# A change to a kernel

A Trainium2 kernel in raw Bass. Each change is traced through the code before it is run; then its result is given, and at the end why.

## The inputs

From the reference program:

~~~python
kernel_name = 'mk_flamingo_gated_d4_seqx_r8_870fe3'
~~~

The reference program's inputs, by name, type and shape:

~~~text
x: float32 [64, 128, 128]
ctx_1024: float32 [64, 120, 128]
mask_1x1xSxS2_ik1: int32 [1, 1, 128, 120]
g_xattn: float32 [4]
g_ffn: float32 [4]
L0_xattn_Wq: float32 [8, 8]
L0_xattn_Wk: float32 [8, 8]
L0_xattn_Wv: float32 [8, 8]
L0_xattn_Wo: float32 [128, 128]
L0_xattn_bo: float32 [128]
L0_ffn_rW1: float32 [64, 128]
L0_ffn_rb1: float32 [64]
L0_ffn_ln_g: float32 [64]
L0_ffn_ln_b: float32 [64]
L0_ffn_rW2: float32 [8, 64]
L0_ffn_rb2: float32 [8]
L0_ffn_qW: float32 [8, 128, 128]
L0_ffn_qb: float32 [8, 128]
L0_ffn_kW: float32 [8, 128, 128]
L0_ffn_kb: float32 [8, 128]
L0_ffn_vW: float32 [8, 128, 128]
L0_ffn_vb: float32 [8, 128]
L0_ffn_oW: float32 [8, 128, 128]
L0_ffn_ob: float32 [8, 128]
L1_xattn_W_out: float32 [128, 128]
L1_ffn_gate_w: float32 [128, 32]
L1_ffn_gate_b: float32 [32]
L1_ffn_w1: float32 [32, 128, 512]
L1_ffn_b1: float32 [32, 512]
L1_ffn_w2: float32 [32, 512, 128]
L1_ffn_b2: float32 [32, 128]
L2_xattn_Wq: float32 [128, 128]
L2_xattn_Wk: float32 [128, 128]
L2_xattn_Wv: float32 [128, 128]
L2_xattn_Wo: float32 [128, 128]
L2_ffn_gate_w: float32 [128, 8]
L2_ffn_w1: float32 [8, 128, 512]
L2_ffn_w2: float32 [8, 512, 128]
L3_xattn_w_sim: float32 [384]
L3_xattn_b_sim: float32 [1]
L3_xattn_W_qv: float32 [512, 128]
L3_xattn_b_qv: float32 [128]
L3_ffn_Win: float32 [128, 64]
L3_ffn_bin_: float32 [64]
L3_ffn_W1: float32 [64, 16]
L3_ffn_b1: float32 [64, 16]
L3_ffn_W2: float32 [64, 16]
L3_ffn_b2: float32 [64]
L3_ffn_Wout: float32 [64, 128]
L3_ffn_bout: float32 [128]
~~~

## The kernel

This version passes the check below. Parts that the changes do not touch are left out, as marked.

~~~python
from contextlib import ExitStack
import concourse.bass as bass
from concourse import mybir
F32 = mybir.dt.float32
F16 = mybir.dt.float16
BF16 = mybir.dt.bfloat16
U32 = mybir.dt.uint32
ALU = mybir.AluOpType
ACT = mybir.ActivationFunctionType
AX = mybir.AxisListType
P = 128
B = 64
S = 128
D = 128
NC = 120
T = B * S
HEADS = 16
HD = D // HEADS
# ... lines 19 to 25 left out
SETS = 4
TERMS = 3
TILE = 64
KROWS = TERMS * 2 * HD
MAXROW = KROWS
def strided(ap, offset, dims):
    return bass.AP(tensor=ap.tensor, offset=offset, ap=dims)
# ... lines 33 to 36 left out
        sb = self.sb
# ... lines 38 to 49 left out
    def sb(self, name, shape, dt=F32, ctx=None):
        return (ctx or self.ctx).enter_context(self.nc.sbuf_tensor(self.unique(name), shape, dt))
# ... lines 52 to 56 left out
    def sem(self, name, ctx):
        s = ctx.enter_context(self.nc.semaphore(name))
        self.numbers.add(s.num)
        return s
# ... lines 61 to 71 left out
        s_x, s_g, s_zero, s_ident = (core.sem(n, ctx) for n in ("li_x", "li_g", "li_zero", "li_ident"))
        s_ctx = [core.sem(f"li_ctx{i}", ctx) for i in range(2)]
        s_tr, s_out = (core.sem(n, ctx) for n in ("li_tr", "li_out"))
# ... lines 75 to 122 left out
def layernorm_transpose(nc, core, name):
# ... lines 124 to 127 left out
    N, PER = B // PARTS, steps // PARTS
    with ExitStack() as ctx:
# ... lines 130 to 135 left out
        s_st, s_ar, s_std, s_rstd, s_xn_dve, s_xn_act, s_tr, s_out = (
            core.sem(f"{name}_{n}", ctx) for n in ("st", "ar", "std", "rstd", "xn_dve", "xn_act", "tr", "out"))
        with nc.Block() as block:
            @block.vector
            def _(dve):
                def moments(part):
                    cols = bass.ds(part * N, N)
# ... lines 143 to 156 left out
                def invert(part):
                    cols = bass.ds(part * N, N)
                    dve.wait_ge(s_std, part + 1)
                    dve.reciprocal(core.rstd[:, cols], std[:, cols]).then_inc(s_rstd, 1)
                    dve.wait_ge(s_rstd, part * 5 + 1)
                    r, t = core.rstd[:, cols], tmp[1][:, cols]
                    dve.scalar_tensor_tensor(t, r, -0.5, r, ALU.mult, ALU.mult).then_inc(s_rstd, 1)
                    dve.wait_ge(s_rstd, part * 5 + 2)
                    dve.tensor_tensor(t, t, tmp[0][:, cols], ALU.mult).then_inc(s_rstd, 1)
                    dve.wait_ge(s_rstd, part * 5 + 3)
                    dve.scalar_tensor_tensor(r, t, 1.5, r, ALU.add, ALU.mult).then_inc(s_rstd, 1)
                    dve.wait_ge(s_rstd, part * 5 + 4)
                    dve.scalar_tensor_tensor(shift[:, cols], core.mean[:, cols], -1.0, r, ALU.mult,
                                             ALU.mult).then_inc(s_rstd, 1)
                    dve.wait_ge(s_rstd, part * 5 + 5)
# ... lines 172 to 201 left out
            def _(act):
                def root(part):
                    act.wait_ge(s_ar, part * 7 + 7)
                    cols = bass.ds(part * N, N)
# ... lines 206 to 210 left out
                def apply(part):
                    act.wait_ge(s_rstd, part * 5 + 5)
                    for k in range(PER):
                        g = part * PER + k
                        act.wait_ge(s_tr, g + 1)
                        for j in range(2, GB):
                            b = g * GB + j
                            ins = act.activation(xn[k % 2][:, j, :], x[:, b, :], ACT.Identity,
                                                 bias=shift[:, bass.ds(b, 1)], scale=core.rstd[:, bass.ds(b, 1)])
# ... lines 220 to 231 left out
def store_output(nc, core, out):
    with ExitStack() as ctx:
        s_st = core.sem("so_store", ctx)
# ... lines 235 to 241 left out
def head_attention(nc, core, name, wq, wk, wv, wo, scale, bias=None, mask=None, ctx_keys=True, experts=1,
                   gate=None, coef=None, sigmoid=False):
    NK = NC if ctx_keys else S
    PAIRS = B // 2
    U = B
    BUFS = 4
    LEAD = BUFS - 1
    UNROLL = 2 * BUFS
    DMAS = 2 + 4
    softmax = not sigmoid
    staged = experts > 1
    krows = KROWS + 1 if softmax and mask is None else KROWS
    x, ident = core.x, core.ident
    with ExitStack() as ctx:
        def sb(n, shape, dt=F32):
            return core.sb(f"{name}_{n}", shape, dt, ctx)
        def sem(n):
            return core.sem(f"{name}_{n}", ctx)
        w_q, w_k, w_v = sb("w_q", [D, D]), sb("w_k", [D, D]), sb("w_v", [D, D])
        w_o = sb("w_o", [P, 2, D])
        if staged:
            next_q, next_k, next_v = sb("next_q", [D, D]), sb("next_k", [D, D]), sb("next_v", [D, D])
            next_o = sb("next_o", [P, 2, D])
        else:
            next_q, next_k, next_v, next_o = w_q, w_k, w_v, w_o
        xs = [sb(f"xs{i}", [D, 2 * S]) for i in range(BUFS)]
        kvs = [sb(f"kvs{i}", [D, 2 * NC]) for i in range(BUFS)] if ctx_keys else xs
        q_half = sb("q_half", [P, 2, 2 * S], F16)
        k_half = sb("k_half", [P, 2, 2 * NK], F16)
# ... lines 271 to 289 stand in the diff
            ones_row = sb("ones_row", [1, NC], BF16)
            maxrow = [sb(f"maxrow{i}", [1, HEADS, S], BF16) for i in range(2)]
        if bias is not None:
            b_q, b_k, b_v = sb("b_q", [P, 1]), sb("b_k", [P, 1]), sb("b_v", [P, 2])
            next_bq, next_bk = (sb("next_bq", [P, 1]), sb("next_bk", [P, 1])) if staged else (b_q, b_k)
        k_dram = nc.dram_tensor(f"{name}_k_dram", (BUFS, TERMS, P, 2 * NK), F16, kind="Internal").ap()
        q_dram = nc.dram_tensor(f"{name}_q_dram", (BUFS, TERMS, P, 2 * S), F16, kind="Internal").ap()
        ps_misc = core.ps(f"{name}_ps_misc", [P, 512], ctx)
        ps_proj = core.ps(f"{name}_ps_proj", [P, 512], ctx)
# ... lines 299 to 328 stand in the diff
                self.u = e * U + k
                self.odd = j % 2
# ... lines 331 to 337 stand in the diff
            def body(e, head, last):
                def at(k, kp, j):
                    s = Slot(e, k, j, head, last)
                    s.pr, s.kp = e * PAIRS + kp, kp
                    slot(s)
# ... lines 343 to 347 left out
                for j in range(UNROLL):
                    at(U - UNROLL + j, PAIRS - BUFS + j // 2, j)
            body(0, True, experts == 1)
            if experts > 2:
                with eng.Fori(1, experts - 1) as e:
# ... lines 353 to 359 stand in the diff
        def pair_index(s):
            return s.kp + LEAD - PAIRS if isinstance(s.kp, int) and s.kp + LEAD >= PAIRS else s.kp + LEAD
        with nc.Block() as block:
            @block.sync
            def _(sp):
                for s in FREE:
                    sp.sem_inc(s, AHEAD[id(s)])
                def load_next(e):
                    sp.dma_start(next_q[:, :], wq[bass.ds(e, 1), :, :].rearrange("a i o -> (a i) o")).then_inc(s_next, 16)
                    sp.dma_start(next_k[:, :], wk[bass.ds(e, 1), :, :].rearrange("a i o -> (a i) o")).then_inc(s_next, 16)
# ... lines 370 to 393 stand in the diff
                        src = k_dram[par].rearrange("a (r h t) n -> h (a r) (t n)", h=2, t=SETS)[h]
                        sp.dma_start(kst[par][TILE * h:TILE * h + KROWS, :, :, :].rearrange("p t i k -> p (t i k)"),
# ... lines 396 to 415 stand in the diff
                pool.memset(zeros[:, :], 0.0).then_inc(s_zero, 1)
                if mask is not None:
                    pool.memset(ones_row[:, :], 1.0).then_inc(s_zero, 1)
                pool.wait_ge(s_zero, 1)
                def plain_copy(dst, src):
                    return pool.tensor_tensor(dst, src, zeros[:, 0:src.shape[1]], ALU.add)
                def copy_pair(pr, kp, par):
                    pool.wait_ge(s_pv, cnt(s_pv, pr - LEAD))
                    todo = [(xs, core.xnT, 2 * S)] + ([(kvs, core.ctxT, 2 * NC)] if ctx_keys else [])
                    for dst, src, n in todo:
                        if isinstance(kp, int):
                            plain_copy(dst[par][:, :], src[:, kp * n:(kp + 1) * n]).then_inc(s_xs, 1)
                        else:
                            pool.tensor_copy(dst[par][:, :], src[:, bass.ds(kp * n, n)]).then_inc(s_xs, 1)
                def make_half(pr, src, half, made, low):
                    pool.tensor_tensor(half[:, 0, :], src[:, :], zeros[:, 0:src.shape[1]], ALU.add).then_inc(made, 1)
# ... lines 432 to 438 left out
                def switch_qk(e):
                    pool.wait_ge(s_next, (e + 1) * NEXT)
                    plain_copy(w_q[:, :], next_q[:, :]).then_inc(s_wqk, 1)
                    plain_copy(w_k[:, :], next_k[:, :]).then_inc(s_wqk, 1)
                    plain_copy(b_q[:, :], next_bq[:, :]).then_inc(s_wqk, 1)
                    plain_copy(b_k[:, :], next_bk[:, :]).then_inc(s_wqk, 1)
                for n in range(LEAD):
                    copy_pair(n, n, n)
                if staged:
                    switch_qk(0)
# ... lines 449 to 455 stand in the diff
                        plain_copy(w_o[:, :, :].rearrange("p h d -> p (h d)"),
                                   next_o[:, :, :].rearrange("p h d -> p (h d)")).then_inc(s_wo, 1)
                    if s.scores and s.more and not s.odd:
                        copy_pair(s.pr + LEAD, pair_index(s), (s.j // 2 + LEAD) % BUFS)
                    if staged and s.at(QK_AT) and not s.last:
                        pool.wait_ge(s_qk, (s.e + 1) * PAIRS)
                        pool.wait_ge(s_qke, cnt(s_qke, (s.e + 1) * (2 * PAIRS)))
# ... lines 463 to 470 left out
            def _(pe):
# ... lines 472 to 478 left out
                def project_v(pr, par, projected):
                    pe.wait_ge(s_qke, cnt(s_qke, projected * 2))
                    for i in range(2):
                        mm = pe.matmul(ps_proj[0:NK, i * D:(i + 1) * D], kvs[par][:, i * NK:(i + 1) * NK], w_v[:, :],
                                       start=True, stop=True)
# ... lines 484 to 490 stand in the diff
                    if mask is not None:
                        for h in range(2):
                            pe.matmul(ps_s[:, 512 * h:512 * h + 4 * NK], core.ident_bf[:, :],
                                      strided(maskneg[:, :], 0, [[NC, P], [0, 4], [1, NC]]), start=True, stop=False,
# ... lines 495 to 504 stand in the diff
                                    mm.then_inc(s_score, 1)
                def score_t(u, p, par, i):
                    banks = [ps_st[(2 * p + h) % 3][0:NK, :] for h in range(2)]
                    if p == 0 and softmax:
                        pe.wait_ge(s_negd, cnt(s_negd, (u + 1) * 16))
                    pe.wait_ge(s_prob, cnt(s_prob, u * 4 + p))
                    if mask is not None:
                        for h in range(2):
                            pe.matmul(banks[h], maskneg[:, :],
                                      strided(core.ident_bf[:, :], 0, [[P, P], [0, 4], [1, P]]),
                                      start=True, stop=False, skip_group_check=True)
                    for c in range(2 * p, 2 * p + 2):
# ... lines 517 to 560 stand in the diff
                        mm = pe.matmul(ps_out, src[:, half * S:(half + 1) * S], w_o[:, half, :], start=half == 0,
# ... lines 562 to 580 stand in the diff
                for n in range(LEAD):
                    project_qk(n, n)
                def slot(s):
                    u, i, live = s.u, s.odd, s.live
                    if s.scores and not s.odd:
# ... lines 586 to 611 stand in the diff
                        project_v(s.pr, s.j // 2, s.pr + LEAD if s.more or s.kp + LEAD == PAIRS else experts * PAIRS)
                    if s.scores and s.odd and s.more:
                        if staged and s.at(QK_AT + 2):
                            pe.wait_ge(s_wqk, 4 * (s.e + 2))
                        project_qk(s.pr + LEAD, (s.j // 2 + LEAD) % BUFS)
                    if live[2]:
                        score_t(u - 2, 1, s.buf(2), i)
# ... lines 619 to 626 stand in the diff
                    act.wait_ge(s_qlo, cnt(s_qlo, pr))
                    act.wait_ge(s_klo, cnt(s_klo, pr))
                    for dst, src, b in ((q_full, ps_proj[:, 0:2 * S], 0), (k_full, ps_proj[:, 256:256 + 2 * NK], 1)):
                        if bias is not None:
                            ins = act.activation(dst[:, :], src, ACT.Identity, bias=(b_q, b_k)[b][:, 0:1])
                        else:
                            ins = act.activation(dst[:, :], src, ACT.Copy)
                        ins.then_inc(s_qke, 1)
                def take_v(pr, par):
                    act.wait_ge(s_pv, cnt(s_pv, pr + 1))
# ... lines 637 to 643 stand in the diff
                    if n == 0:
# ... lines 645 to 659 stand in the diff
                        dst = qbd[par][MAXROW:TILE + MAXROW + 1:TILE, :, :, i, :].rearrange("p t s q -> p (t s) q")
                    else:
                        dst = maxrow[i][:, :, :]
                    act.dma_start(dst, negmax[:, :]).then_inc(s_negd, 16)
                for n in range(LEAD):
                    take_qk(n)
                def slot(s):
# ... lines 667 to 684 stand in the diff
                for i in range(BUFS):
                    dve.memset(qbd[i][:, :, :, :, :], 0.0).then_inc(s_clear, 1)
                    if softmax and mask is None:
# ... lines 688 to 704 stand in the diff
                def maxima(u, p, i):
# ... lines 706 to 727 stand in the diff
                    by = gate[:, bass.ds(k * experts + e, 1)] if gate is not None else coef
                    dve.scalar_tensor_tensor(xb, ps_out, by, xb, ALU.mult, ALU.add).then_inc(s_upd, 1)
                def add_folded(e):
                    dve.wait_ge(s_fold, e + 1)
                    dve.tensor_tensor(next_o[0:1, 1, :], next_o[0:1, 1, :], ps_fold, ALU.add).then_inc(s_folded, 1)
                if staged:
# ... lines 734 to 756 stand in the diff
    lead = -(-depth // unroll) * unroll
    for i in range(lead):
        slot(i, i % unroll, lambda d, i=i: 0 <= i - d < n)
    with eng.Fori(lead // unroll, n // unroll) as it:
# ... lines 761 to 765 left out
    def __init__(self, core, name, ctx, ahead=0):
        self.sem, self.ahead = core.sem(name, ctx), ahead
# ... lines 768 to 773 left out
def project_tokens(nc, core, name, srcT, w, M, dst, bias=None):
    GB = 4
    steps = B // GB
    with ExitStack() as ctx:
        w_sb = core.sb("w_sb", [P, P], ctx=ctx)
        b_sb = core.sb("b_sb", [P, 1], ctx=ctx)
        rows = [core.sb(f"rows{i}", [P, GB * S], ctx=ctx) for i in range(2)]
# ... lines 781 to 783 left out
        s_mm, s_rows, s_tr, s_out = (Signal(core, f"{name}_{n}", ctx, a) for n, a in
                                     (("mm", 0), ("rows", 2), ("tr", 2), ("out", 2)))
# ... lines 786 to 835 left out
        s_in, s_tr, s_out = (Signal(core, f"{name}_{n}", ctx, a) for n, a in (("in", 0), ("tr", 2), ("out", 2)))
# ... lines 837 to 862 left out
def top_two(nc, core, name, logits, E, oh, w, rank=None):
    with ExitStack() as ctx:
        desc_i = core.sb("desc_i", [P, E], mybir.dt.int32, ctx)
        desc = core.sb("desc", [P, E], ctx=ctx)
        top = [core.sb(f"top{i}", [P, B], ctx=ctx) for i in range(2)]
# ... lines 868 to 873 left out
        with nc.Block() as block:
# ... lines 875 to 881 left out
            def _(dve):
                done = [0]
# ... lines 884 to 989 left out
def context_attention(nc, core, name, w_out, scale, coef, mix=None):
# ... lines 991 to 995 left out
        probs = [core.sb(f"{name}_probs{i}", [P, GB, P], ctx=ctx) for i in range(2)]
# ... lines 997 to 999 left out
        sums = [core.sb(f"{name}_sums{i}", [P, GB], ctx=ctx) for i in range(2)]
        recip = [core.sb(f"{name}_recip{i}", [P, GB], ctx=ctx) for i in range(2)]
# ... lines 1002 to 1011 left out
        ps_s, ps_t, ps_a, ps_o = ([core.ps(f"{name}_{n}{i}", [P, 512], ctx) for i in range(2)]
                                  for n in ("ps_s", "ps_t", "ps_a", "ps_o"))
        s_w, s_small, s_zero = (core.sem(f"{name}_{n}", ctx) for n in ("w", "small", "zero"))
        s_val = [core.sem(f"{name}_val{i}", ctx) for i in range(4)]
        s_query, s_score, s_max, s_exp, s_rec, s_pn, s_tr, s_pt, s_av, s_at, s_out, s_upd = (
            Signal(core, f"{name}_{n}", ctx, 4) for n in
            ("query", "score", "max", "exp", "rec", "pn", "tr", "pt", "av", "at", "out", "upd"))
# ... lines 1019 to 1190 left out
def best_token_context(nc, core, name, w_sim, w1, b_sim, hc):
    GB = 4
    steps = B // GB
    with ExitStack() as ctx:
        own = core.sb("own", [P, B, 1], ctx=ctx)
        best = core.sb("best", [P, P], ctx=ctx)
        wide = nc.dram_tensor(f"{name}_wide", (B, S), F32, kind="Internal").ap()
# ... lines 1198 to 1203 left out
            top, total, weight = (core.sb(n, [P, 1], ctx=ictx) for n in ("top", "total", "weight"))
# ... lines 1205 to 1302 left out
def dense_experts(nc, core, name, w1_dram, w2_dram, gate):
    GB, CH = 4, F2 // P
# ... lines 1305 to 1312 left out
        s_h, s_rel, s_y, s_upd = (Signal(core, f"{name}_{n}", ctx, a) for n, a in
                                  (("h", 0), ("rel", 4), ("y", 2), ("upd", 3)))
# ... lines 1315 to 1380 left out
    with nc.allow_non_contiguous_dma(reason="a few thousand words of weights, once"):
# ... lines 1382 to 1394 left out
def feature_mlps(nc, core, name, inp, coef, out):
    CHUNK, HALF = 1024, 64
    N = B * S // 2 // CHUNK
# ... lines 1398 to 1409 left out
        ps_s = [core.ps(f"ps_s{i}", [P, CHUNK], ctx) for i in range(2)]
        ps_g = core.ps("ps_g", [P, CHUNK], ctx)
        ps_o = [core.ps(f"ps_o{i}", [P, 4 * D], ctx) for i in range(2)]
        s_diag, s_prep, s_bias, s_s, s_hid, s_byd, s_byp, s_gsb, s_out, s_upd, s_st = (
            core.sem(f"{name}_{n}", ctx) for n in
            ("diag", "prep", "bias", "s", "hid", "byd", "byp", "gsb", "out", "upd", "st"))
# ... lines 1416 to 1464 left out
                def project_out(i, q):
                    pe.wait_ge(s_gsb, i + 1)
                    pe.wait_ge(s_upd, 2 * (i * (PER // 4) + q))
                    for b in range(4):
                        cols = slice((4 * q + b) * S, (4 * q + b + 1) * S)
                        for half in range(2):
                            rows = slice(HALF * half, HALF * half + HALF)
                            mm = pe.matmul(ps_o[half][:, b * D:(b + 1) * D], g[i % 2][rows, cols], w_out[rows, :],
                                           start=True, stop=True)
                    mm.then_inc(s_out, 1)
# ... lines 1475 to 1517 left out
                def update(i, q):
                    k = i * (PER // 4) + q
                    dve.wait_ge(s_out, k + 1)
                    for half in range(2):
                        dve.wait_ge(s_bias, 2 * k + half + 1)
                        for b in range(4):
                            xb = core.x[:, batches(i, q)[half] + b, :]
                            ins = dve.scalar_tensor_tensor(xb, ps_o[half][:, b * D:(b + 1) * D], coef, xb, ALU.mult,
                                                           ALU.add)
                        ins.then_inc(s_upd, 1)
# ... lines 1528 to 1538 left out
def dispatch_tables(nc, core, inp, place, fetch, weight):
    with ExitStack() as ctx:
# ... lines 1541 to 1550 left out
        before = core.sb("before", [P, P], ctx=ctx)
        ones = core.sb("ones", [P, P], ctx=ctx)
        pos, full, row, base = (core.sb(n, [P, B], ctx=ctx) for n in ("pos", "full", "row", "base"))
        N, BANKS = B * E1, B * E1 // 512
# ... lines 1555 to 1611 left out
FILL = 8
# ... lines 1613 to 1665 left out
def expert_mlps(nc, core, name, inp, xe, ye):
    CH, FC, HALF = ROWS1 // P, F1 // P, ROWS1 // 2
    with ExitStack() as ctx:
        rows = [core.sb(f"rows{i}", [P, CH, D], ctx=ctx) for i in range(2)]
# ... lines 1670 to 1681 left out
        s_st = [core.sem(f"{name}_st{i}", ctx) for i in range(2)]
        s_tr, s_xT, s_h, s_gelu, s_y, s_out = (Signal(core, f"{name}_{n}", ctx, a) for n, a in (
            ("tr", 2), ("xT", 2), ("h", 8), ("gelu", 8), ("y", 4), ("out", 3)))
# ... lines 1685 to 1788 left out
        s_upd = Signal(core, "ga_upd", ctx, 3)
# ... lines 1790 to 1830 left out
def routed_experts(nc, core, inp):
    xe = nc.dram_tensor("f1_xe", (E1 * ROWS1, D), F32, kind="Internal").ap()
# ... lines 1833 to 1847 left out
        core = Core(nc, ctx)
        core.inp = inp
# ... lines 1850 to 1899 left out
def output_rows(np, wo, bo=None):
# ... lines 1901 to 2003 left out
~~~

## The check

Each version is built for the chip and then run in the instruction-level simulator with its race detector on. The run must end, and the outputs must be finite and agree with the reference within bounds. A version can fail by a data race, a semaphore race, a deadlock, NaN or inf, wrong values, a read of memory that it has not written, or a refusal by the build. The simulator fills memory that was never written with NaN and refuses most reads of bytes that still belong to an earlier tile. The race detector takes semaphore waits and drains, with what follows from them, as order. Queue order serves between TensorE's matmuls and transposes, except in the row-tile case below; on another engine it does not order a compute instruction's write after an earlier compute instruction's read, whatever the distance. It also counts as data races, when nothing orders them, two engines on one PSUM bank and 32-partition quadrant, reads included; two matmuls from different row tiles of one tiling mode into one bank and quadrant; and two Pool instructions in which different Q7 cores both read or both write the same 16 partitions, the cores being counted from each operand's start partition. A wait on an engine's compute instruction covers its earlier compute instructions. Most reads of SBUF or PSUM bytes last written under another tensor's name are refused, padding included.

## Change 1, to the kernel above

~~~diff
--- before.py
+++ after.py
@@ -271,19 +271,16 @@
         zeros = sb("zeros", [P, 2 * S])
         q_full, k_full = sb("q_full", [P, 2 * S]), sb("k_full", [P, 2 * NK])
         kst = [sb(f"kst{i}", [P, SETS, 2, NK], F16) for i in range(BUFS)]
-        qbd = [sb(f"qbd{i}", [P, SETS, 2, 2, S], F16) for i in range(BUFS)]
+        qbd = [sb(f"qbd{i}", [P, 2, SETS, 2, S], F16) for i in range(BUFS)]
         vpad = [[sb(f"vpad{i}{j}", [P, SETS, 4, 32]) for j in range(2)] for i in range(BUFS)]
         probs = [sb(f"probs{i}", [P, SETS, 4 * S]) for i in range(2)]
-        o_sb = [sb(f"o_sb{i}", [P, 2 * S]) for i in range(2)]
+        o_sb = [sb(f"o_sb{i}", [P, 2 * S]) for i in range(4)]
         if softmax:
             rowmax = [sb(f"rowmax{i}", [P, HEADS]) for i in range(2)]
             negmax = sb("negmax", [HEADS, S], BF16 if mask is not None else F16)
-            sums = sb("sums", [P, S])
-            recip = sb("recip", [P, S])
-            is_sum = sb("is_sum", [P, 2])
-            sum_last = sb("sum_last", [P, 32])
-            o_norm = sb("o_norm", [P, 2 * S])
-            spread = sb("spread", [P, 2, P])
+            sums = [sb(f"sums{i}", [P, S]) for i in range(2)]
+            recip = [sb(f"recip{i}", [P, S]) for i in range(2)]
+            o_norm = [sb(f"o_norm{i}", [P, 2 * S]) for i in range(2)]
         if mask is not None:
             maskraw = sb("maskraw", [P, NC], mybir.dt.int32)
             maskneg = sb("maskneg", [P, NC], BF16)
@@ -299,30 +296,33 @@
         ps_po = core.ps(f"{name}_ps_o", [P, 512], ctx)
         ps_s = core.ps(f"{name}_ps_s", [P, 1024], ctx)
         ps_st = [core.ps(f"{name}_ps_st{i}", [P, 512], ctx) for i in range(3)]
-        ps_fold, ps_mt, ps_out = ps_misc[0:1, 0:D], ps_misc[0:HEADS, 256:384], ps_misc[:, 384:512]
-        ps_o, ps_sum = ps_po[:, 0:2 * S], ps_po[:, 2 * S:4 * S]
+        ps_fold, ps_out = ps_misc[0:1, 0:D], ps_misc[:, 384:512]
+        ps_o, ps_mt = ps_po[:, 0:2 * S], ps_po[0:HEADS, 2 * S:3 * S]
         s_const, s_zero, s_clear, s_ones, s_mask = (sem(n) for n in ("const", "zero", "clear", "ones", "mask"))
-        s_next, s_wqk, s_wv, s_wo, s_fold, s_folded = (sem(n) for n in ("next", "wqk", "wv", "wo", "fold", "folded"))
+        s_next, s_next_o, s_wqk, s_wv, s_wo, s_fold, s_folded = (
+            sem(n) for n in ("next", "next_o", "wqk", "wv", "wo", "fold", "folded"))
         s_xs, s_qk, s_qke, s_qhi, s_khi, s_qlo, s_klo, s_bounce = (
             sem(n) for n in ("xs", "qk", "qke", "qhi", "khi", "qlo", "klo", "bounce"))
         s_stack = [sem(f"stack{i}") for i in range(BUFS)]
         s_pv, s_v, s_score, s_max, s_mt, s_neg, s_negd, s_st, s_prob = (
             sem(n) for n in ("pv", "v", "score", "max", "mt", "neg", "negd", "st", "prob"))
-        s_av, s_sumc, s_o, s_rec, s_sum, s_norm, s_out, s_upd = (
-            sem(n) for n in ("av", "sumc", "o", "rec", "sum", "norm", "out", "upd"))
+        s_av, s_o, s_rec, s_mul, s_norm, s_out, s_upd = (sem(n) for n in ("av", "o", "rec", "mul", "norm", "out", "upd"))
+        s_sums = [sem(f"sums{i}") for i in range(2)]
         AHEAD = {id(s_qke): 2, id(s_qlo): 1, id(s_klo): 1, id(s_bounce): 1, id(s_pv): 4, id(s_v): 6, id(s_max): 2,
-                 id(s_mt): 2, id(s_neg): 1, id(s_negd): 1, id(s_st): 32, id(s_prob): 9, id(s_av): 8, id(s_sumc): 1,
-                 id(s_o): 1, id(s_rec): 1, id(s_sum): 1, id(s_norm): 3, id(s_out): 3, id(s_upd): 6}
-        FREE = (s_qke, s_qlo, s_klo, s_bounce, s_pv, s_v, s_max, s_mt, s_neg, s_negd, s_st, s_prob, s_av, s_sumc, s_o,
-                s_rec, s_sum, s_norm, s_out, s_upd)
+                 id(s_mt): 2, id(s_neg): 1, id(s_negd): 1, id(s_st): 32, id(s_prob): 9, id(s_av): 8,
+                 id(s_o): 4, id(s_rec): 3, id(s_norm): 4, id(s_out): 4, id(s_upd): 8}
+        FREE = (s_qke, s_qlo, s_klo, s_bounce, s_pv, s_v, s_max, s_mt, s_neg, s_negd, s_st, s_prob, s_av, s_o,
+                s_rec, s_norm, s_out, s_upd)
         def cnt(s, n):
             return n + AHEAD[id(s)]
-        CONST = 32 * softmax + 16 * (mask is not None)
-        NEXT = 16 * (4 if bias is None else 7)
-        CLEARS = 4 * BUFS if softmax and mask is None else 3 * BUFS
-        ONES = 2 + 4 * BUFS
+        CONST = 16
+        NEXT = 16 * (3 if bias is None else 5)
+        NEXT_O = 16 * (SETS + 1 if bias is None else 2 * SETS + 1)
+        CLEARS = (4 * BUFS if softmax and mask is None else 3 * BUFS) + (1 if bias is None else 2)
+        ONES = 4 * BUFS
         n_xs = 2 if ctx_keys else 1
-        FOLD_AT, QK_AT, V_AT, LOAD_AT, WO_AT = U - 8, U - 2 * LEAD - 1, U - 2, 6, 4
+        LAST = 7
+        QK_AT, V_AT, FOLD_AT, WO_AT, LOAD_AT, LOAD_O_AT = U - 2 * LEAD - 1, U - 2, U - 2, LAST - 1, 5, U - 8
         class Slot:
             def __init__(self, e, k, j, head, last, scores=True):
                 self.e, self.k, self.j, self.scores, self.last = e, k, j, scores, last
@@ -331,7 +331,7 @@
                 static = isinstance(k, int)
                 self.at = (lambda n: static and k == n)
                 self.more = not (last and static and k // 2 + LEAD >= PAIRS)
-                self.live = [((not head or not static or k >= lag) and (scores or k - U < lag)) for lag in range(6)]
+                self.live = [((not head or not static or k >= lag) and (scores or k - U < lag)) for lag in range(LAST + 1)]
             def buf(self, lag):
                 return ((self.j - lag) % UNROLL) // 2
         def steps(eng, slot):
@@ -353,7 +353,7 @@
                     body(e, False, False)
             if experts > 1:
                 body(experts - 1, False, True)
-            for j in range(5):
+            for j in range(LAST):
                 s = Slot(experts - 1, U + j, j, False, True, scores=False)
                 s.pr, s.kp = experts * PAIRS + j // 2, PAIRS + j // 2
                 slot(s)
@@ -370,24 +370,32 @@
                     if bias is not None:
                         sp.dma_start(next_bq[:, :], bias[0][bass.ds(e, 1), :].rearrange("a n -> n a")).then_inc(s_next, 16)
                         sp.dma_start(next_bk[:, :], bias[1][bass.ds(e, 1), :].rearrange("a n -> n a")).then_inc(s_next, 16)
-                        sp.dma_start(b_v[:, :], bias[2][bass.ds(e, 1), :, :].rearrange("a p h -> (a p) h")
-                                     ).then_inc(s_next, 16)
                     sp.dma_start(next_v[:, :], wv[bass.ds(e, 1), :, :].rearrange("a i o -> (a i) o")).then_inc(s_next, 16)
-                    sp.dma_start(next_o[:, :, :], wo[bass.ds(e, 1), :, :, :].rearrange("a h p n -> (a p) h n")
-                                 ).then_inc(s_next, 16)
+                def load_output_rows(e, sets):
+                    for t in sets:
+                        rows, side = (slice(HD * t, P), 0) if t < 3 else (slice(24, P), 1)
+                        src = wo[bass.ds(e, 1), side, :, :].rearrange("a (s r) n -> (a s) r n", s=4)
+                        r = HD * t if t < 3 else 24
+                        sp.dma_start(next_o[t::4, t % 2, :], src[:, r:r + HD, :]).then_inc(s_next_o, 16)
+                def load_output_bias(e):
+                    sp.dma_start(next_o[0:1, 1, :], wo[bass.ds(e, 1), 1, 0, :]).then_inc(s_next_o, 16)
+                def load_value_bias(e, sets):
+                    for t in sets:
+                        r, side = (HD * t, 0) if t < 3 else (24, 1)
+                        src = bias[2][bass.ds(e, 1), :, side].rearrange("a (s r) -> (a s) r", s=4)
+                        with nc.allow_non_contiguous_dma(reason="a few words per expert"):
+                            sp.dma_start(b_v[t::4, t % 2:t % 2 + 1], src[:, r:r + HD]).then_inc(s_next_o, 16)
                 load_next(0)
-                if softmax:
-                    sp.dma_start(spread[:, :, :], core.inp["spread"]).then_inc(s_const, 16)
-                    sp.dma_start(is_sum[:, :], core.inp["is_sum"]).then_inc(s_const, 16)
                 if mask is not None:
                     sp.dma_start(maskraw[:, :], mask).then_inc(s_const, 16)
-                def stack_pair(pr, par):
+                def write_pair(pr, par):
                     sp.wait_ge(s_qlo, cnt(s_qlo, pr + 1))
                     sp.wait_ge(s_klo, cnt(s_klo, pr + 1))
                     sp.dma_start(k_dram[par, 0:2].rearrange("a p n -> p a n"), k_half[:, :, :]).then_inc(s_bounce, 16)
                     sp.dma_start(k_dram[par, 2], k_half[:, 0, :]).then_inc(s_bounce, 16)
                     sp.dma_start(q_dram[par, 1:3].rearrange("a p n -> p a n"), q_half[:, :, :]).then_inc(s_bounce, 16)
                     sp.dma_start(q_dram[par, 0], q_half[:, 0, :]).then_inc(s_bounce, 16)
+                def stack_pair(pr, par):
                     sp.wait_ge(s_bounce, cnt(s_bounce, (pr + 1) * 64))
                     sp.wait_ge(s_st, cnt(s_st, (pr - BUFS + 1) * 8))
                     for h in range(2):
@@ -396,20 +404,44 @@
                                      src).then_inc(s_stack[par], 16)
                     for s in range(4):
                         half, row = s // 2, TILE * (s % 2)
-                        src = q_dram[par].rearrange("a (d s t) n -> s (a d) t n", s=4, t=SETS)[s]
-                        sp.dma_start(qbd[par][row + half:row + KROWS:2, :, half, :, :].rearrange("p t i q -> p t (i q)"),
+                        src = q_dram[par].rearrange("a (d s t) n -> s (a d) (t n)", s=4, t=SETS)[s]
+                        sp.dma_start(qbd[par][row + half:row + KROWS:2, half, :, :, :].rearrange("p t i q -> p (t i q)"),
                                      src).then_inc(s_stack[par], 16)
+                def move_sums(u, i, n):
+                    sp.wait_ge(s_o, cnt(s_o, u + 1))
+                    sp.wait_ge(s_rec, cnt(s_rec, u - 1))
+                    sp.dma_start(sums[i][0::2, :], o_sb[n][1::2, 0:S]).then_inc(s_sums[i], 16)
+                    sp.dma_start(sums[i][1::2, :], o_sb[n][0::2, S:2 * S]).then_inc(s_sums[i], 16)
                 sp.wait_ge(s_clear, CLEARS)
+                load_output_rows(0, range(SETS))
+                load_output_bias(0)
+                if bias is not None:
+                    load_value_bias(0, range(SETS))
                 for n in range(LEAD):
-                    stack_pair(n, n)
+                    write_pair(n, n)
+                    if n < LEAD - 1:
+                        stack_pair(n, n)
                 def slot(s):
+                    if s.live[4] and softmax:
+                        move_sums(s.u - 4, s.odd, (s.j - 4) % 4)
                     if staged and s.at(LOAD_AT) and not s.last:
                         sp.wait_ge(s_wqk, (s.e + 1) * 4)
                         sp.wait_ge(s_wv, s.e + 1)
+                        load_next(s.e + 1)
+                    if staged and s.at(LOAD_O_AT) and not s.last:
                         sp.wait_ge(s_wo, s.e + 1)
-                        load_next(s.e + 1)
+                        load_output_rows(s.e + 1, (0, 1))
+                    if staged and s.at(LOAD_O_AT + 1) and not s.last:
+                        load_output_rows(s.e + 1, (2, 3))
+                    if staged and s.at(LOAD_O_AT + 2) and not s.last:
+                        load_output_bias(s.e + 1)
+                        load_value_bias(s.e + 1, (0, 1))
+                    if staged and s.at(LOAD_O_AT + 3) and not s.last:
+                        load_value_bias(s.e + 1, (2, 3))
+                    if s.scores and not s.odd and (s.more or s.kp + LEAD == PAIRS):
+                        stack_pair(s.pr + LEAD - 1, (s.j // 2 + LEAD - 1) % BUFS)
                     if s.odd and s.scores and s.more:
-                        stack_pair(s.pr + LEAD, (s.j // 2 + LEAD) % BUFS)
+                        write_pair(s.pr + LEAD, (s.j // 2 + LEAD) % BUFS)
                 steps(sp, slot)
             @block.gpsimd
             def _(pool):
@@ -449,7 +481,17 @@
                     plain_copy(w_v[:, :], next_v[:, :]).then_inc(s_wv, 1)
                 for n in range(LEAD):
                     make_halves(n)
+                def normalise(u, i, n):
+                    pool.wait_ge(s_rec, cnt(s_rec, u + 1))
+                    pool.wait_ge(s_out, cnt(s_out, u - 1))
+                    pool.tensor_tensor(o_norm[i][:, :].rearrange("p (h q) -> p h q", h=2),
+                                       o_sb[n][:, :].rearrange("p (h q) -> p h q", h=2),
+                                       recip[i][:, :].unsqueeze(1).to_broadcast([P, 2, S]), ALU.mult).then_inc(s_mul, 1)
+                    pool.wait_ge(s_mul, u + 1)
+                    pool.memset(o_norm[i][0:1, S:2 * S], 1.0).then_inc(s_norm, 1)
                 def slot(s):
+                    if s.live[6] and softmax:
+                        normalise(s.u - 6, s.odd, (s.j - 6) % 4)
                     if staged and s.at(WO_AT) and s.scores:
                         pool.wait_ge(s_out, cnt(s_out, s.e * U))
                         pool.wait_ge(s_folded, s.e + 1)
@@ -484,7 +526,7 @@
                     mm.then_inc(s_pv, 1)
                 def transpose_maxima(u, i):
                     pe.wait_ge(s_max, cnt(s_max, (u + 1) * 2))
-                    pe.wait_ge(s_upd, cnt(s_upd, u - 4))
+                    pe.wait_ge(s_o, cnt(s_o, u - 2))
                     pe.transpose(ps_mt, rowmax[i][:, :], ident[:, :]).then_inc(s_mt, 1)
                 def score(u, p, par, i):
                     pe.wait_ge(s_max, cnt(s_max, u * 2 + p))
@@ -495,10 +537,10 @@
                                       skip_group_check=True)
                     for c in range(2 * p, 2 * p + 2):
                         for half in range(2):
-                            col = (2 * (c % 2) + half) * NK
+                            col = (2 * half + c % 2) * NK
                             for h in range(2):
                                 rows = slice(TILE * h, TILE * h + KROWS)
-                                mm = pe.matmul(ps_s[:, 512 * h + col:512 * h + col + NK], qbd[par][rows, c, half, i, :],
+                                mm = pe.matmul(ps_s[:, 512 * h + col:512 * h + col + NK], qbd[par][rows, half, c, i, :],
                                                kst[par][rows, c, i, :], start=mask is None, stop=True,
                                                skip_group_check=mask is not None)
                                 if c % 2 == 1 and half == 1:
@@ -517,44 +559,32 @@
                         cols = slice((c % 2) * 2 * S, (c % 2 + 1) * 2 * S)
                         for h in range(2):
                             rows = slice(TILE * h, TILE * h + krows)
-                            mm = pe.matmul(banks[h][:, cols], kst[par][rows, c, i, :], qbd[par][rows, c, :, i, :],
+                            mm = pe.matmul(banks[h][:, cols], kst[par][rows, c, i, :], qbd[par][rows, :, c, i, :],
                                            start=mask is None, stop=mask is None, skip_group_check=mask is not None)
                             if mask is None and c % 2 == 1:
                                 mm.then_inc(s_st, 1)
                     if mask is not None:
                         for h in range(2):
-                            pe.matmul(banks[h], ones_row[:, :], maxrow[i][:, 8 * h + 4 * p:8 * h + 4 * p + 4, :],
-                                      start=False, stop=True, skip_group_check=True).then_inc(s_st, 1)
-                def weigh(u, pair, par, i):
+                            top = maxrow[i][:, 8 * h:8 * h + 8, :].rearrange("a (s c) q -> a c s q", s=2)
+                            pe.matmul(banks[h], ones_row[:, :], top[:, 2 * p:2 * p + 2, :, :], start=False, stop=True,
+                                      skip_group_check=True).then_inc(s_st, 1)
+                def weigh(u, pair, par, i, after):
                     pe.wait_ge(s_v, cnt(s_v, (pair + 1) * 2))
                     pe.wait_ge(s_o, cnt(s_o, u))
-                    if softmax:
-                        pe.wait_ge(s_norm, cnt(s_norm, u))
+                    if after is not None:
+                        pe.wait_ge(s_neg, cnt(s_neg, after))
                     for c in range(SETS):
                         if c % 2 == 0:
                             pe.wait_ge(s_prob, cnt(s_prob, u * 4 + c + 2))
-                        cols = slice(0, S) if c < 3 else slice(S, 2 * S)
+                        cols = slice((c % 2) * S, (c % 2 + 1) * S)
                         for s in range(4):
                             part = (2 * (c % 2) + s // 2) * S
                             mm = pe.matmul(ps_o[32 * s:32 * s + 32, cols], vpad[par][i][0:NK, c, s, :],
-                                           probs[i][0:NK, 2 * (c // 2) + s % 2, part:part + S], start=c == 0, stop=c == 3,
-                                           skip_group_check=True)
-                    if softmax:
-                        for s in range(4):
-                            part = (2 + s // 2) * S
-                            mm = pe.matmul(ps_o[32 * s:32 * s + 32, 0:S], sum_last[0:NK, :],
-                                           probs[i][0:NK, 2 + s % 2, part:part + S], start=False, stop=True,
+                                           probs[i][0:NK, 2 * (c // 2) + s % 2, part:part + S], start=c < 2, stop=c >= 2,
                                            skip_group_check=True)
                     mm.then_inc(s_av, 1)
-                def spread_sums(u):
-                    pe.wait_ge(s_rec, cnt(s_rec, u + 1))
-                    pe.wait_ge(s_o, cnt(s_o, u + 1))
-                    for half in range(2):
-                        mm = pe.matmul(ps_sum[:, half * S:(half + 1) * S], spread[:, half, :], recip[:, :],
-                                       start=True, stop=True)
-                    mm.then_inc(s_sum, 1)
-                def project_out(u, i):
-                    src, ready = (o_norm, s_norm) if softmax else (o_sb[i], s_o)
+                def project_out(u, i, n):
+                    src, ready = (o_norm[i], s_norm) if softmax else (o_sb[n], s_o)
                     pe.wait_ge(ready, cnt(ready, u + 1))
                     pe.wait_ge(s_upd, cnt(s_upd, u))
                     for half in range(2):
@@ -562,19 +592,19 @@
                                        stop=half == 1)
                     mm.then_inc(s_out, 1)
                 def fold_bias(e):
-                    pe.wait_ge(s_next, (e + 1) * NEXT)
+                    pe.wait_ge(s_next_o, (e + 1) * NEXT_O)
                     for half in range(2):
                         mm = pe.matmul(ps_fold, b_v[:, half:half + 1], next_o[:, half, :], start=half == 0,
                                        stop=half == 1)
                     mm.then_inc(s_fold, 1)
                 pe.wait_ge(s_clear, CLEARS)
                 if softmax:
-                    pe.wait_ge(s_const, CONST)
                     pe.wait_ge(s_ones, ONES)
                 if mask is not None:
                     pe.wait_ge(s_zero, 2)
                     pe.wait_ge(s_mask, 1)
                 pe.wait_ge(s_next, NEXT)
+                pe.wait_ge(s_next_o, NEXT_O)
                 if staged:
                     fold_bias(0)
                     pe.wait_ge(s_wqk, 4)
@@ -586,26 +616,21 @@
                         pe.wait_ge(s_stack[s.j // 2], (s.pr - s.j // 2) * (4 * DMAS) + 16 * DMAS)
                     if live[1] and softmax:
                         transpose_maxima(u - 1, 1 - i)
-                    if staged and s.at(FOLD_AT) and not s.last:
-                        fold_bias(s.e + 1)
                     if s.scores and softmax:
                         score(u, 0, s.j // 2, i)
-                    if live[4] and softmax:
-                        spread_sums(u - 4)
-                    if live[5]:
-                        if live[1] and softmax:
-                            pe.wait_ge(s_neg, cnt(s_neg, u))
-                        if staged and s.at(FOLD_AT) and not s.last:
-                            pe.wait_ge(s_folded, s.e + 2)
-                        if staged and s.at(5):
+                    if live[7]:
+                        if staged and s.at(7):
                             pe.wait_ge(s_wo, s.e + 1)
-                        project_out(u - 5, 1 - i)
+                        project_out(u - 7, 1 - i, (s.j - 7) % 4)
+                    if staged and s.at(FOLD_AT) and not s.last:
+                        pe.wait_ge(s_upd, cnt(s_upd, u - 6))
+                        fold_bias(s.e + 1)
+                    if live[3]:
+                        weigh(u - 3, s.pr - 2 + i, s.buf(3), 1 - i, u if live[1] and softmax else None)
                     if s.scores and softmax:
                         score(u, 1, s.j // 2, i)
                     if live[2]:
                         score_t(u - 2, 0, s.buf(2), i)
-                    if live[3]:
-                        weigh(u - 3, s.pr - 2 + i, s.buf(3), 1 - i)
                     if s.scores and not s.odd:
                         if staged and s.at(0):
                             pe.wait_ge(s_wv, s.e + 1)
@@ -619,8 +644,6 @@
                 steps(pe, slot)
             @block.scalar
             def _(act):
-                if softmax:
-                    act.wait_ge(s_const, CONST)
                 act.wait_ge(s_clear, CLEARS)
                 def take_qk(pr):
                     act.wait_ge(s_qk, pr + 1)
@@ -637,7 +660,7 @@
                     act.wait_ge(s_av, cnt(s_av, (pr - BUFS + 1) * 2))
                     for i in range(2):
                         src = ps_proj[0:NK, i * D:(i + 1) * D].rearrange("p (t s d) -> p t s d", t=SETS, s=4)
-                        dst = strided(vpad[par][i][:, :, :, :], 0, [[512, NK], [136, SETS], [32, 4], [1, HD]])
+                        dst = strided(vpad[par][i][:, :, :, :], 0, [[512, NK], [129, SETS], [32, 4], [4, HD]])
                         act.activation(dst, src, ACT.Copy).then_inc(s_v, 1)
                 def exponents(u, n, i):
                     act.wait_ge(s_st, cnt(s_st, u * 4 + n + 1))
@@ -645,15 +668,11 @@
                         act.wait_ge(s_av, cnt(s_av, u - 1))
                     act.activation(probs[i][0:NK, n, :], ps_st[n % 3][0:NK, :], ACT.Sigmoid if sigmoid else ACT.Exp,
                                    scale=scale).then_inc(s_prob, 1)
-                def take_o(u, i):
+                def take_o(u, n):
                     act.wait_ge(s_av, cnt(s_av, u + 1))
                     done = s_norm if softmax else s_out
-                    act.wait_ge(done, cnt(done, u - 1))
-                    if softmax:
-                        act.wait_ge(s_rec, cnt(s_rec, u))
-                        act.activation(sums[:, :], ps_o[:, 0:S], ACT.Identity, bias=is_sum[:, 1:2],
-                                       scale=is_sum[:, 0:1]).then_inc(s_sumc, 1)
-                    act.activation(o_sb[i][:, :], ps_o, ACT.Copy).then_inc(s_o, 1)
+                    act.wait_ge(done, cnt(done, u - 3))
+                    act.activation(o_sb[n][:, :], ps_o, ACT.Copy).then_inc(s_o, 1)
                 def place_maxima(u, par, i):
                     act.wait_ge(s_neg, cnt(s_neg, u + 1))
                     if mask is None:
@@ -667,18 +686,18 @@
                     u, i, live = s.u, s.odd, s.live
                     if live[1] and softmax:
                         place_maxima(u - 1, s.buf(1), 1 - i)
+                    if live[3]:
+                        take_o(u - 3, (s.j - 3) % 4)
                     if live[2]:
                         exponents(u - 2, 0, i)
                         exponents(u - 2, 1, i)
-                    if live[3]:
-                        take_o(u - 3, 1 - i)
-                    if live[2]:
-                        exponents(u - 2, 2, i)
-                        exponents(u - 2, 3, i)
                     if s.scores and not s.odd:
                         take_v(s.pr, s.j // 2)
                     if s.scores and s.odd and s.more:
                         take_qk(s.pr + LEAD)
+                    if live[2]:
+                        exponents(u - 2, 2, i)
+                        exponents(u - 2, 3, i)
                 steps(act, slot)
             @block.vector
             def _(dve):
@@ -688,17 +707,16 @@
                         dve.memset(kst[i][:, :, :, :], 1.0).then_inc(s_clear, 1)
                     for j in range(2):
                         dve.memset(vpad[i][j][:, :, :, :], 0.0).then_inc(s_clear, 1)
+                dve.memset(next_o[:, :, :], 0.0).then_inc(s_clear, 1)
+                if bias is not None:
+                    dve.memset(b_v[:, :], 0.0).then_inc(s_clear, 1)
                 if softmax:
-                    dve.memset(sum_last[:, :], 0.0).then_inc(s_ones, 1)
-                    dve.wait_ge(s_ones, 1)
-                    dve.memset(sum_last[:, 27:28], 1.0).then_inc(s_ones, 1)
                     dve.wait_ge(s_clear, CLEARS)
                     for i in range(BUFS):
                         for j in range(2):
-                            dve.memset(strided(vpad[i][j][:, :, :, :], 24, [[512, P], [129, 3], [32, 4]]), 1.0
-                                       ).then_inc(s_ones, 1)
-                            dve.memset(strided(vpad[i][j][:, :, :, :], 384, [[512, P], [32, 4]]), 1.0
-                                       ).then_inc(s_ones, 1)
+                            for first in (1, 128):
+                                dve.memset(strided(vpad[i][j][:, :, :, :], first, [[512, P], [258, 2], [32, 4], [4, HD]]), 1.0
+                                           ).then_inc(s_ones, 1)
                 if mask is not None:
                     dve.wait_ge(s_const, CONST)
                     dve.tensor_scalar(maskneg[:, :], maskraw[:, :], 0.0, MASKED, ALU.is_equal, ALU.mult).then_inc(s_mask, 1)
@@ -706,22 +724,17 @@
                     dve.wait_ge(s_score, u * 4 + 2 * p + 2)
                     if p == 0:
                         dve.wait_ge(s_mt, cnt(s_mt, u - 1))
-                    dve.tensor_reduce(rowmax[i][:, :].rearrange("q (h n) -> q h n", h=2)[:, :, 4 * p:4 * p + 4],
-                                      ps_s[:, :].rearrange("q (h c) -> q h c", h=2)[:, :, 0:4 * NK]
-                                      .rearrange("q h (n k) -> q h n k", n=4), AX.X, ALU.max).then_inc(s_max, 1)
+                    dve.tensor_reduce(strided(rowmax[i][:, :], 2 * p, [[HEADS, P], [8, 2], [4, 2], [1, 2]]),
+                                      strided(ps_s[:, :], 0, [[1024, P], [512, 2], [2 * NK, 2], [NK, 2], [1, NK]]),
+                                      AX.X, ALU.max).then_inc(s_max, 1)
                 def negate(u):
                     dve.wait_ge(s_mt, cnt(s_mt, u + 1))
                     dve.wait_ge(s_negd, cnt(s_negd, u * 16))
                     dve.tensor_scalar(negmax[:, :], ps_mt, -1.0, None, ALU.mult).then_inc(s_neg, 1)
-                def invert(u):
-                    dve.wait_ge(s_sumc, cnt(s_sumc, u + 1))
-                    dve.wait_ge(s_sum, cnt(s_sum, u))
-                    dve.reciprocal(recip[:, :], sums[:, :]).then_inc(s_rec, 1)
-                def normalise(u, i):
-                    dve.wait_ge(s_sum, cnt(s_sum, u + 1))
-                    dve.wait_ge(s_o, cnt(s_o, u + 1))
-                    dve.wait_ge(s_out, cnt(s_out, u))
-                    dve.tensor_tensor(o_norm[:, :], o_sb[i][:, :], ps_sum, ALU.mult).then_inc(s_norm, 1)
+                def invert(u, half, i):
+                    dve.wait_ge(s_sums[i], half * 32 + 32)
+                    dve.wait_ge(s_norm, cnt(s_norm, u - 1))
+                    dve.reciprocal(recip[i][:, :], sums[i][:, :]).then_inc(s_rec, 1)
                 def update(u, k, e):
                     dve.wait_ge(s_out, cnt(s_out, u + 1))
                     xb = x[:, k, :]
@@ -734,23 +747,21 @@
                     add_folded(0)
                 def slot(s):
                     u, i, live = s.u, s.odd, s.live
-                    if staged and s.at(FOLD_AT) and not s.last:
-                        add_folded(s.e + 1)
                     if live[1] and softmax:
                         negate(u - 1)
                     if s.scores and softmax:
                         maxima(u, 0, i)
-                    if live[4] and softmax:
-                        normalise(u - 4, i)
-                    if live[5]:
-                        if isinstance(s.k, int) and s.k < 5:
-                            update(u - 5, s.k + U - 5, s.e - 1)
+                    if live[7]:
+                        if isinstance(s.k, int) and s.k < 7:
+                            update(u - 7, s.k + U - 7, s.e - 1)
                         else:
-                            update(u - 5, s.k - 5, s.e)
+                            update(u - 7, s.k - 7, s.e)
+                    if staged and s.at(FOLD_AT) and not s.last:
+                        add_folded(s.e + 1)
                     if s.scores and softmax:
                         maxima(u, 1, i)
-                    if live[3] and softmax:
-                        invert(u - 3)
+                    if live[5] and softmax:
+                        invert(u - 5, s.pr - 3 + i, 1 - i)
                 steps(dve, slot)
                 dve.wait_ge(s_upd, cnt(s_upd, experts * U))
 def skewed(eng, n, depth, unroll, slot):
~~~

### Trace

1. Hunks in order.
   - Buffers: `qbd` becomes [P, half, SETS, i, S]. `o_sb` has 4 copies; `sums`, `recip` and `o_norm` have 2. `sum_last`, `spread` and `is_sum` go.
   - PSUM: `ps_mt` moves from the misc bank to `ps_po[0:16, 256:384]`, and `ps_sum` goes.
   - Semaphores: `s_next_o`, `s_mul` and `s_sums[2]` are new; `AHEAD`, `NEXT`, `NEXT_O`, `CLEARS` and `ONES` are recounted; lags run to 7.
   - SP: `load_output_rows`, bias loads, a split `write_pair`/`stack_pair`, and `move_sums`.
   - Pool: `normalise`.
   - PE: column order in `score`, new `start`/`stop` flags in `weigh`, and a reordered slot.
   - ACT: `vpad` stride 129/4, `take_o` into 4 buffers.
   - DVE: clears, ones columns, `maxima`, `invert`.

2. `qbd` and the maxima. `score` puts head (h, half, c) at `512*h + (2*half + c%2)*NK`. The reduce reads steps 512, 2*NK, NK, 1 and writes `rowmax` at 8h + 4*half + 2p + c%2. For c=3, half=1, h=0 this gives p=1 and index 0+4+2+1 = 7. `place_maxima` flattens (half, set), so index 7 is half 1, set 3. The read has four free dims, as many as the 4-D layout has. In the mask branch, `(s c) -> c s q` yields c, half, q, which matches the bank columns. Consistent.

3. DMA shapes. `next_o[t::4, t % 2, :]` is [32, D] against a source of [4, 8, D]. The unchanged `act.dma_start(dst, negmax[:, :])` already pairs [2, 8, S] with [16, S], so matching is by element order. Row 4*(8s+r)+t receives row 32s+8t+r. Is that the partition where `weigh` puts the value? `vpad` offset 129t+32s+4d is set t, column 32s+4d+t. With output tile s, set t and dim d land at partition 32s+4d+t, column half t%2. The rows agree.

4. The ones columns. `first` = 1 gives offset 1+4d+32s in set 0, and 259 = 2*128+3 in set 2. `first` = 128 gives column 4d of set 1, and 386 = 3*128+2 in set 3. So set 0's sum should appear at partition 4d+1, columns 0:S, and set 2's at 4d+3. Sets 1 and 3 use 4d and 4d+2 in S:2S. `move_sums` copies `o_sb[n][1::2, 0:S]` to `sums[i][0::2, :]`, so `sums[4d]` takes set 0's sum. The intended layout is right, provided `ps_o` really holds those sums.

5. Ordering of the sums chain. `s_rec` starts at 3. `move_sums(u)` waits cnt(u-1) = u+2, meaning the inverts up to u-2 are done, so both `sums[i]` and `s_sums[i]` are quiet before reuse. `invert(u-5, s.pr-3+i, 1-i)`: at u=5, pr=2, i=1, this is unit 0, half 0, buffer 0, wait 32. At u=6, pr=3, it is unit 1, half 0, buffer 1, wait 32. At u=7, unit 2, half 1, wait 64. Both 16-counts of a unit are required. `take_o(u)` waits cnt(s_norm, u-3) = u+1, so the normalise of u-4 has freed that `o_sb`. Closed.

6. Bank `ps_po`. `transpose_maxima(u-1)` waits cnt(s_o, u-3) = u+1, so `take_o(u-4)` has read the bank. `weigh(u-3)` waits `s_neg` at u+1, so `negate(u-1)` has read `ps_mt`. `take_o(u-3)` follows `weigh` through `s_av`. No two engines are in quadrant 0 together.

7. Bank `ps_misc` at slot 62. `fold_bias` waits cnt(s_upd, u-6), covering update u-7. `add_folded` precedes `maxima(u, 1)` on DVE. The next slot's `score(u, 0)` waits for that `s_max` before `project_out`, so for softmax the read is ordered.

8. The new accumulate flags. `cols = slice((c % 2) * S, (c % 2 + 1) * S)` with `start=c < 2, stop=c >= 2`. The intent is two groups, c=0,2 in columns 0:128 and c=1,3 in columns 128:256. Are both groups open at once in one bank and quadrant? `ps_o` is 256 fp32 columns of the one-bank `ps_po`, and tile s writes partitions 32s..32s+31 for every c. The loop over c is outermost, so the order in quadrant 0 is c=0, 1, 2, 3.

9. The bits by hand, quadrant 0. c=0 has `start`: it clears the bits of the whole bank in the quadrant, writes 0:128 and sets those bits. c=1 has `start`: it clears the whole bank again, including the bits of 0:128, writes 128:256 and sets only those. c=2 has no `start` and finds 0:128 clear, so it overwrites. c=3 finds 128:256 set and adds. The Trainium skill's page "PSUM — Partial Sum Buffer" states this case: a second `first_mm` in the same bank and quadrant clears the first group's bits, and that group's next matmul overwrites its partial sum.

10. Could the model clear only the columns written? The old code used `start=c == 0` and sent c=3, without `start`, alone into S:2S. That c=3 write is right for a second unit only if the c=0 start in columns 0:S (or another start elsewhere in the bank) cleared S:2S. The passing version therefore relies on the bank-wide clear. `skip_group_check=True` leaves the group check silent.

11. The consequence. After c=2 overwrites, columns 0:S hold only set 2. `vpad` set 2 has values at 4d+2, ones at 4d+3 and zeros at 4d and 4d+1 from the memset. So `ps_o` in 0:S is 0 at 4d and 0 at 4d+1: set 0's value and its sum are both lost. `take_o` copies the zeros, `move_sums` puts 0 into `sums[4d]`, and `dve.reciprocal(recip[i][:, :], sums[i][:, :])` gives inf there. `normalise` multiplies `o_sb[4d, 0:S]` = 0 by inf, which is NaN, and `project_out` spreads it into `x`. This happens at the first unit. In a sigmoid call there is no reciprocal, and set 0 would only be missing, finite but wrong.

12. Remaining places. `NEXT_O` counts 5 loads, or 9 with bias, as issued. `WO_AT` = 6 waits for all e*U outputs, the last of which is projected at slot 6, and PE waits `s_wo` at slot 7. `s_mul` orders the row-0 memset after the multiply. `next_o` and `b_v` are zeroed before the strided loads, through `CLEARS`.

13. Weighing. Ordering and layout hold where the printed lines decide them. The double `start` in `weigh` is certain on every schedule and loses set 0. In softmax calls it turns a sum into zero, so inf and then NaN arise before any comparison of values. Plain wrong values are the second possibility, if only sigmoid attention were used. The forecast is inf/NaN.

Verdict before the run: it produces NaN or inf (chance of passing: 4 in 100).

### Result

The version produced NaN or inf.

~~~text
NonfiniteError: x0_recip0 has 8192 nonfinite elements, 25%
~~~

## Trying a fix

Steps 8 to 11 found this fault: `start=c < 2`. In `x0_recip0`, 25% matches the 32 of 128 rows at 4d; the 8192 is not recounted. A repair can clear each quadrant once, at c=0, so that c=1 overwrites clear bits and c=2, c=3 add.

~~~diff
--- before.py
+++ after.py
@@ -581,5 +581,5 @@
                             part = (2 * (c % 2) + s // 2) * S
                             mm = pe.matmul(ps_o[32 * s:32 * s + 32, cols], vpad[par][i][0:NK, c, s, :],
-                                           probs[i][0:NK, 2 * (c // 2) + s % 2, part:part + S], start=c < 2, stop=c >= 2,
+                                           probs[i][0:NK, 2 * (c // 2) + s % 2, part:part + S], start=c == 0, stop=c >= 2,
                                            skip_group_check=True)
                     mm.then_inc(s_av, 1)
~~~

For every tile s, c=0 clears the bank's bits in its quadrant. c=1 then finds columns S:2S clear and overwrites, while c=2 and c=3 add, so all four sums reach `sums`. The transpose into `ps_mt` is issued before `weigh` and never between its matmuls. No count or space changes. The remaining risk is a race or layout slip after the first reciprocal, which the early stop may have hidden; the printed waits and row maps agree, so a pass is likelier. Chance of passing: 79 in 100.

The patched version passed the check.

The pass confirms that one start per quadrant removes the non-finite values and that no second fault was hidden behind them in this check; the patched version was not run on a chip. The patch cures the fault: the same matmuls run in the same order, now as one group per quadrant. It adds no wait and gives up no overlap or part of the change. No other printed place needs mending.

## Why change 1 failed

The rule is on the Trainium skill's page "PSUM — Partial Sum Buffer": a matmul with `first_mm` clears the written-bits of the whole 2 KiB bank in the quadrants it writes, and a later matmul without it overwrites where the bit is clear. Before the change these lines were protected by the single `start=c == 0`. A chip would be harmed too: the page reports the lost partial sum as measured, with no error raised.

The trace in hindsight. The forecast was right. Steps 8 to 11 decided it and hold: the loop order, the bits traced over c = 0 to 3, and the zero sum reaching the reciprocal.

The failing run and the pass of the patched version, which differ only in the start flag, bear out step 10's bank-wide clear. The NaN after the multiply in step 11 was not reported: the message names the reciprocal's output. Its count fits the read in `normalise`, where `to_broadcast([P, 2, S])` takes each row of `recip[i]` twice: 32 rows at 4d give 32 * 2 * 128 = 8192 of 128 * 2 * 128 = 32768 elements, which is 25%. The message does not say that it counts that read, so this is inferred. The sigmoid case of steps 11 and 13 was not shown either. Step 7 closes the `ps_fold` read only "for softmax"; the pass shows no race in the check, but does not settle the order for a staged sigmoid call. Step 8's one-bank, fp32 `ps_po` rests on `core.ps`, whose definition is not printed.

To carry over. When a change turns one accumulation group into two interleaved groups in one PSUM bank and quadrant, trace the written-bits matmul by matmul: a second start makes the first group's next matmul overwrite its partial sum.
